# A change to a kernel

A Trainium2 kernel in raw Bass for eight cores. Each change is traced through the code before it is run; then its result is given, and at the end why.

## The inputs

From the reference program:

~~~python
kernel_name = 'mk_decoder_preln_d2_seqx_r8_5d44d4'
~~~

The reference program's inputs, by name, type and shape, before any split over the cores:

~~~text
x: float32 [128, 64, 128]
ctx_1024: float32 [128, 64, 128]
L0_attn_Wq: float32 [128, 128]
L0_attn_Wk: float32 [128, 128]
L0_attn_Wv: float32 [128, 128]
L0_attn_Wo: float32 [128, 128]
L0_xattn_igate_w: float32 [8, 384]
L0_xattn_igate_b: float32 [8]
L0_xattn_fgate_w: float32 [8, 384]
L0_xattn_fgate_b: float32 [8]
L0_xattn_ln_scale: float32 [128]
L0_ffn_gate_w: float32 [8, 128]
L0_ffn_W1: float32 [8, 192, 128]
L0_ffn_W2: float32 [8, 128, 96]
L0_ffn_Ws1: float32 [384, 128]
L0_ffn_Ws2: float32 [128, 192]
L1_attn_ln_gamma: float32 [128]
L1_attn_ln_beta: float32 [128]
L1_attn_Wq: float32 [128, 128]
L1_attn_bq: float32 [128]
L1_attn_Wk: float32 [128, 128]
L1_attn_bk: float32 [128]
L1_attn_Wv: float32 [128, 128]
L1_attn_bv: float32 [128]
L1_attn_Wo: float32 [128, 128]
L1_attn_bo: float32 [128]
L1_xattn_Wq: float32 [128, 128]
L1_xattn_bq: float32 [128]
L1_xattn_Wk: float32 [128, 128]
L1_xattn_bk: float32 [128]
L1_xattn_Wv: float32 [128, 128]
L1_xattn_bv: float32 [128]
L1_xattn_Wo: float32 [128, 128]
L1_xattn_bo: float32 [128]
L1_ffn_wg1: float32 [128, 32]
L1_ffn_bg1: float32 [32]
L1_ffn_wg2: float32 [32, 40]
L1_ffn_bg2: float32 [40]
L1_ffn_We: float32 [20, 128, 128]
L1_ffn_be: float32 [20, 128]
~~~

## The kernel

This version passes the check below. Parts that the changes do not touch are left out, as marked.

~~~python
import concourse.bass as bass
from concourse import mybir
from contextlib import ExitStack
fp32 = mybir.dt.float32
bf16 = mybir.dt.bfloat16
ALU = mybir.AluOpType
ACT = mybir.ActivationFunctionType
AX = mybir.AxisListType
CORES = 8
P = 128
SEQ = 64
BPT = P // SEQ
D = 128
LN_EPS = 1e-5
TG = 2
NB = TG * BPT
TOK = TG * P
# ... lines 18 to 22 left out
class Bank:
    def __init__(self, ap):
        self.ap, self.left = ap, None
    def claim(self, pe):
        if self.left:
            pe.wait_ge(*self.left)
class Idle:
    def __init__(self, g):
        self.zeros, self.set = g.sb("idle_zeros", [P, P], bf16), g.sem("idle_set")
    def setup_pool(self, pool):
        pool.memset(self.zeros[:, :], 0.0).then_inc(self.set, 1)
    def work(self, pe, bank, count):
# ... lines 35 to 41 stand in the diff
        self.now = None
    def use(self, act, name):
        if self.now != name:
            act.preload_act_table_set(name)
        self.now = name
class LayerNorm:
    def __init__(self, g, name, tiles, by_pool=(), twice=False):
        self.eps, self.tables, self.by_pool, self.twice = g.ln_eps, g.tables, by_pool, twice
        self.roots_of = 2 if twice else 1
        if by_pool:
            self.v, self.halves = (g.sb(f"{name}_{k}", [P, self.roots_of, TG]) for k in ("shifted", "halves"))
# ... lines 53 to 59 left out
    def setup_pool(self, pool):
        if self.by_pool:
            pool.memset(self.halves[:, :, :], -0.5).then_inc(self.halves_set, 1)
# ... lines 63 to 69 left out
    def roots(self, act, first):
        q = slice(first, first + TG)
# ... lines 72 to 81 left out
    def powers(self, pool, first, call):
        q = slice(first, first + TG)
# ... lines 84 to 91 left out
        pool.tensor_tensor(self.rstd[:, :, q], v[:, :, :], self.halves[:, :, :], ALU.pow).then_inc(self.root_step, 1)
# ... lines 93 to 102 left out
def linear_attention(g):
    HD = 8
    NH = D // HD
    KVW = D + NH
    EVERY = 2
    NORM, PROJECT, ROPE, SUMS, OUT, WEIGH, FINAL, ADD = 1, 2, 3, 4, 5, 6, 7, 8
    N = g.tiles // TG
    BY_DVE = 2
    s = Stage()
    ln = LayerNorm(g, "la_ln", g.tiles)
    wqkv, wo, rope_c, rope_s, kv_mask = (g.c[k] for k in ("la_wqkv", "la_wo", "rope_c", "rope_s", "kv_mask"))
    xn = g.sb("la_xn", [P, TG, D])
    xnT = g.sb("la_xnT", [D, TOK])
# ... lines 116 to 131 stand in the diff
     qT_done, o_done, den_step, at_done, atT_ready, atT_done, y_done, x_new) = (
        g.sem("la_" + k) for k in (
            "ones_set", "xn_done", "xnT_ready", "xnT_done", "qkv_done", "rope_ab", "rope_sum", "v_done", "qk_done",
            "kv_sum", "kvm_done", "qT_ready", "qT_done", "o_done", "den_step", "at_done", "atT_ready", "atT_done",
            "y_done", "x_new"))
    s.x_ready = lambda j: (x_new, j + 1)
    s.added = lambda j: EVERY * j + ADD
# ... lines 139 to 149 stand in the diff
                ln.wait_roots(engine, j)
                if j >= 1:
                    engine.wait_ge(xnT_ready, j)
                for k in range(TG):
                    engine.tensor_scalar(xn[:, k, :], g.x[:, TG * j + k, :], ln.mean(TG * j + k), ln.scale(TG * j + k),
                                         ALU.subtract, ALU.mult).then_inc(xn_done, 1)
    def pe(pe, t):
        for j in group(t, PROJECT):
            if j == 1:
                g.idle.work(pe, qkv_b[0], 6)
            pe.wait_ge(xnT_done, j + 1)
# ... lines 161 to 167 stand in the diff
            pe.wait_ge(qk_done, j + 1)
            qT_b.claim(pe)
            for k in range(TG):
# ... lines 171 to 186 stand in the diff
            y_b.claim(pe)
            for k in range(TG):
                mm = pe.matmul(y_ps[:, D * k:D * k + D], atT[:, P * k:P * k + P], wo[:, :], start=True, stop=True)
            mm.then_inc(y_done, 1)
            y_b.left = (x_new, j + 1)
        for j in group(t, NORM):
            pe.wait_ge(xn_done, TG * j + TG)
            xnT_b.claim(pe)
            for k in range(TG):
                mm = pe.transpose(xnT_ps[:, P * k:P * k + P], xn[:, k, :], g.ident[:, :])
# ... lines 197 to 203 stand in the diff
            for k in range(TG):
                for h in range(BPT):
                    r = slice(SEQ * h, SEQ * h + SEQ)
                    mm = pe.matmul(o_ps[r, k, :], qT[:, P * k + SEQ * h:P * k + SEQ * h + SEQ], kvm[:, k, h, :], start=True, stop=True)
            mm.then_inc(o_done, 1)
            o_b.left = (at_done, j + 1)
        for j in group(t, WEIGH):
            g.idle.work(pe, y_b, 4 if j == N - 1 else 0)
            pe.wait_ge(at_done, j + 1)
            y_b.claim(pe)
# ... lines 214 to 216 left out
            y_b.left = (atT_done, j + 1)
    def act(act, t):
        for j in group(t, FINAL):
# ... lines 220 to 222 left out
            act.activation(atT[:, :], y_ps, ACT.Copy).then_inc(atT_done, 1)
        for j in group(t, OUT):
# ... lines 225 to 227 left out
            act.activation(qT[:, :], qT_ps, ACT.Copy).then_inc(qT_done, 1)
        for j in group(t, SUMS):
# ... lines 230 to 232 left out
            act.activation(qk[:, :, :], ra[:, :, :], ACT.Relu).then_inc(qk_done, 1)
# ... lines 234 to 236 left out
            ln.roots(act, TG * j)
        for j in group(t, NORM):
            act.wait_ge(xnT_ready, j + 1)
            if j >= 1:
# ... lines 241 to 253 stand in the diff
            pool.wait_ge(rope_ab, 2 * j + 2)
            av = ra[:, :, :].rearrange("p t (n two) -> p (t n) two", two=2)
            bv = rb[:, :, :].rearrange("p t (n two) -> p (t n) two", two=2)
            pool.tensor_tensor(av, av, bv[:, :, ::-1], ALU.add).then_inc(rope_sum, 1)
    def dve(dve, t):
# ... lines 259 to 262 left out
        for j in group(t, WEIGH):
# ... lines 264 to 266 left out
            dve.tensor_scalar(den[:, :, :], o_ps[:, :, D:KVW], 1e-6, None, ALU.add).then_inc(den_step, 1)
# ... lines 268 to 270 left out
            dve.tensor_tensor(at[:, :, :].rearrange("p t (h e) -> p t h e", h=NH),
                              o_ps[:, :, 0:D].rearrange("p t (h e) -> p t h e", h=NH),
                              den[:, :, :].unsqueeze(3).to_broadcast([P, TG, NH, HD]), ALU.mult).then_inc(at_done, 1)
# ... lines 274 to 277 left out
        for j in group(t, ROPE):
# ... lines 279 to 283 left out
            for to, angles in ((ra, rope_c), (rb, rope_s)):
                dve.tensor_tensor(to[:, :, :], qkv_ps[:, :, 0:2 * D], angles[:, :].unsqueeze(1).to_broadcast([P, TG, 2 * D]),
                                  ALU.mult).then_inc(rope_ab, 1)
        for j in group(t, OUT):
# ... lines 288 to 290 left out
            dve.tensor_tensor(kvm[:, :, :, :], kv_ps, kv_mask[:, :].unsqueeze(1).unsqueeze(1).to_broadcast([D, TG, BPT, KVW]),
                              ALU.mult).then_inc(kvm_done, 1)
    s.pe, s.act, s.pool, s.dve, s.setup_pool = pe, act, pool, dve, setup_pool
    return s
def mlstm(g, x_ready):
    N = g.tiles // TG
    NH, HD = 8, 16
    HP = NH // 2
    VW = HD + 1
    GW = 32
# ... lines 301 to 304 left out
    EVERY = 4
    EXP, WEIGH, VALUES, LAST = 1, 1, 2, 4
# ... lines 307 to 311 left out
    causal = g.sb("ml_causal16", [P, SEQ], bf16)
# ... lines 313 to 320 left out
    ones, zeros = g.sb("ml_ones", [P, SEQ]), g.sb("ml_zeros", [P, SEQ])
    f_abs, f_min, cs, gg, cm, floor = (g.sb("ml_" + k, [P, SEQ]) for k in ("f_abs", "f_min", "cs", "gg", "cm", "floor"))
# ... lines 323 to 326 left out
    ln, ln_h = LayerNorm(g, "ml_ln", g.tiles), LayerNorm(g, "ml_lnh", TG, by_pool=[N - 1])
    row_b, out_b = g.main[0:NB], g.main[4:6]
# ... lines 329 to 331 left out
    s_all = g.main_all[:, 0:HP, 0:TOK].rearrange("p h (b t) -> p h b t", b=NB)
    e_all = g.main_all[:, 0:NB, TOK:TOK + HP * SEQ]
# ... lines 334 to 337 left out
    (consts_set, vB_set, casts_done, q_done, qT_in_ps, kT_in_ps, qT_done, kT_done, kE_done, vB_done, gates_ready, f_step,
     gate_step, argL_done, argR_done, scores_ready, exps_done, c_done, fl_ready, fl_done, pv_done, den_step, h_done, hn_done, x_new) = (
        g.sem("ml_" + k) for k in (
            "consts_set", "vB_set", "casts_done", "q_done", "qT_in_ps", "kT_in_ps", "qT_done", "kT_done", "kE_done", "vB_done",
            "gates_ready", "f_step", "gate_step", "argL_done", "argR_done", "scores_ready", "exps_done", "c_done", "fl_ready", "fl_done",
            "pv_done", "den_step", "h_done", "hn_done", "x_new"))
# ... lines 344 to 348 left out
    def prepared(t, step):
        steps = lambda j: FIRST_STEPS if j == 0 else SECOND_STEPS if j == 1 else STEPS
        return [j for j in range(N) if t == EVERY * j - steps(j)[step]]
    def group(t, lag):
        return only((t - lag) // EVERY, N) if (t - lag) % EVERY == 0 else ()
    def tile(t, lag):
        return [(j, k) for k in range(TG) for j in group(t, lag + k)]
    def setup_pool(pool):
        ln_h.setup_pool(pool)
        pool.memset(ones[:, :], 1.0).then_inc(consts_set, 1)
        pool.memset(zeros[:, :], 0.0).then_inc(consts_set, 1)
# ... lines 360 to 365 left out
    def pool(pool, t):
        if t == EVERY * (N - 1) + LAST + 1:
            ln_h.powers(pool, 0, N - 1)
        for j in prepared(t, "args"):
# ... lines 370 to 372 left out
            pool.tensor_tensor(argL[:, j % 2, :, :], gg[:, :].unsqueeze(1).to_broadcast([P, 2, SEQ]),
                               m_par[:, :].unsqueeze(2).to_broadcast([P, 2, SEQ]), ALU.mult).then_inc(argL_done, 1)
            pool.wait_ge(gate_step, j * 6 + 5)
            pool.tensor_tensor(argR[:, j % 2, :, :], cm[:, :].unsqueeze(1).to_broadcast([P, HP, SEQ]),
                               m_hp[:, :].unsqueeze(2).to_broadcast([P, HP, SEQ]), ALU.mult).then_inc(argR_done, 1)
            pool.wait_ge(argR_done, j + 1)
        for j in prepared(t, "masks"):
# ... lines 380 to 384 left out
            for h2 in range(2):
                pool.tensor_tensor(kE[:, j % 2, :, h2, :], by_row(kT[:, :]), m_h2[:, h2:h2 + 1].unsqueeze(2).to_broadcast([D, NB, SEQ]),
                                   ALU.mult).then_inc(kE_done, 1)
            pool.wait_ge(kE_done, 2 * j + 2)
        for j in prepared(t, "values"):
# ... lines 390 to 392 left out
            if j >= 2:
                pool.wait_ge(pv_done, TG * (j - 1))
            for h2 in range(2):
                r = slice(SEQ * h2, SEQ * h2 + SEQ)
# ... lines 397 to 400 left out
    def act(act, t):
# ... lines 402 to 425 left out
        for j in prepared(t, "q_copy"):
# ... lines 427 to 429 left out
            act.activation(qT[:, j % 2, :], qT_ps, ACT.Copy).then_inc(qT_done, 1)
        for j in prepared(t, "k_copy"):
# ... lines 432 to 435 left out
            act.activation(kT[:, :], kT_ps, ACT.Copy).then_inc(kT_done, 1)
# ... lines 437 to 441 left out
    def pe(pe, t):
        for j in group(t, 0):
# ... lines 444 to 458 left out
            for b in range(NB):
                r = slice(GW * b, GW * b + GW)
                pe.matmul(e_ps[b], argL[r, u, :, :], ones_hp[r, :, :], start=False, stop=False,
                          tile_position=(GW * b, 0), skip_group_check=True)
            pe.wait_ge(argR_done, j + 1)
            for b in range(NB):
                r = slice(GW * b, GW * b + GW)
                mm = pe.matmul(e_ps[b], ones_h2[r, :, :], argR[r, u, :, :], start=False, stop=True,
                               tile_position=(GW * b, 0), skip_group_check=True)
# ... lines 468 to 470 left out
        for j, k in tile(t, VALUES):
# ... lines 472 to 482 left out
            mm.then_inc(pv_done, 1)
# ... lines 484 to 495 left out
        for j in prepared(t, "gates"):
# ... lines 497 to 502 left out
            for gate, to in ((1, f_ps), (0, i_ps)):
                for b in range(NB):
                    pe.matmul(to[GW * b:GW * b + GW, :], wg[:, 0, gate, :], qT[:, j % 2, SEQ * b:SEQ * b + SEQ], start=True, stop=False,
                              tile_position=(0, GW * b), skip_group_check=True)
                for b in range(NB):
                    mm = pe.matmul(to[GW * b:GW * b + GW, :], wgc[:, gate, :], kT[:, SEQ * b:SEQ * b + SEQ], start=False, stop=True,
                                   tile_position=(0, GW * b), skip_group_check=True)
# ... lines 510 to 526 left out
    def normalise(dve, j):
        o = g.main_all[:, 4:6, 0:NH * VW].rearrange("p t (h v) -> p t h v", v=VW)
        sums = o[:, :, :, HD]
        dve.wait_ge(pv_done, TG * j + TG)
# ... lines 531 to 540 left out
        dve.tensor_tensor(h[:, j % 2, :, :].rearrange("p t (h e) -> p t h e", h=NH), o[:, :, :, 0:HD],
                          den[:, :, :].unsqueeze(3).to_broadcast([P, TG, NH, HD]), ALU.mult).then_inc(h_done, 1)
    def dve(dve, t):
        for j in group(t, WEIGH):
            dve.wait_ge(exps_done, j + 1)
            if j >= 1:
                dve.wait_ge(pv_done, TG * j)
# ... lines 548 to 563 left out
        for j in prepared(t, "stats"):
            dve.wait_ge(*x_ready(j))
            ln.statistics(dve, group_rows(g, j))
            if j == 0:
                dve.wait_ge(g.mid, 16)
                dve.tensor_copy(causal[:, :], causal32[:, :]).then_inc(casts_done, 1)
# ... lines 570 to 578 left out
        for j in prepared(t, "scans"):
# ... lines 580 to 596 left out
            dve.tensor_tensor_scan(cm[:, :], zeros[:, :], gg[:, :], -1e30, ALU.add, ALU.max).then_inc(gate_step, 1)
# ... lines 598 to 600 left out
            dve.tensor_tensor(floor[:, :], cs[:, :], cm[:, :], ALU.add).then_inc(gate_step, 1)
    s.pe, s.act, s.pool, s.dve, s.setup_pool = pe, act, pool, dve, setup_pool
    return s
def router(g, name, hidden, x_ready, warm):
    if hidden:
        ROOTS, NORM, TURN, COPY, HIDDEN, GELU, LOGITS, BEST, EXP, SECOND, WEIGHTS = 0, 1, 1, 2, 2, 3, 3, 4, 4, 5, 6
    else:
        ROOTS, NORM, TURN, COPY, LOGITS, BEST, EXP, SECOND, WEIGHTS = 1, 2, 3, 4, 5, 6, 7, 7, 8
    N, EVERY = g.tiles // TG, 4
# ... lines 610 to 612 left out
    E = 20 if hidden else 8
# ... lines 614 to 687 left out
    def act_first(act, t):
        for j in group(t, COPY):
            act.wait_ge(tr_ready, j + 1)
            act.activation(xT[:, TOK * j:TOK * j + TOK], tr_ps, ACT.Copy).then_inc(xT_done, 1)
# ... lines 692 to 724 left out
    def dve(dve, t):
# ... lines 726 to 734 left out
        for b in block(t, BEST):
            dve.wait_ge(lg_ready, b + 1)
            if hidden:
                dve.tensor_tensor(lg[:, :, :], lg_ps, bg2.unsqueeze(1).to_broadcast([P, BT, E]), ALU.add).then_inc(lg_done, 1)
# ... lines 739 to 753 left out
def silu_experts(g, router, x_ready):
    N, E, UNITS = g.tiles // TG, 8, 8
    SILU, HIDDEN, WEIGHT, WEIGH, DOWN, HB = 1, 2, 3, 4, 5, 4
# ... lines 757 to 760 left out
    UP = 3
# ... lines 762 to 768 left out
    hid = g.sb("se_hid", [P, HB, TOK])
    hw = g.sb("se_hw", [P, 2, TOK])
    yT = g.sb("se_yT", [D, TOK])
    up_b, b_b, out_b = g.main[0:UP], g.main[3:5], g.main[5]
    f0 = g.front[0]
    rw_ps = f0.ap[0:E + 1, 0:TOK]
    turn_b = lambda k: f0 if k < N - 1 else out_b
# ... lines 776 to 781 left out
    ALL = N * UNITS
# ... lines 783 to 788 left out
    def group(t, lag):
        return only((t - lag) // UNITS, N) if (t - lag) % UNITS == 0 else ()
    def act(act, t):
        for k in range(3):
            if t == CASTS[k]:
# ... lines 794 to 796 left out
                act.activation(sel[PARTS[k], :, :], sel32, ACT.Copy).then_inc(casts_done, 1)
        for k in group(t, OUT):
# ... lines 799 to 801 left out
            act.activation(yT[:, :], out_ps, ACT.Copy).then_inc(yT_done, 1)
# ... lines 803 to 808 left out
        for k in group(t, 0):
            act.wait_ge(cleared, 3)
            act.wait_ge(rwT_ready, k + 1)
            act.activation(rw[PARTS[0], k % 2, :], rw_ps, ACT.Copy).then_inc(rw_part, 1)
        for k in group(t, 1):
            act.wait_ge(rw_part, k * 4 + 2)
            act.activation(rw[PARTS[1], k % 2, :], rest[:, :], ACT.Copy).then_inc(rw_part, 1)
    def pe(pe, t):
        for n in only(t, ALL):
            k, unit = n // UNITS, n % UNITS
            bank = up_b[n % UP]
# ... lines 820 to 823 left out
            bank.claim(pe)
            for half in range(2):
                mm = pe.matmul(bank.ap[:, TOK * half:TOK * half + TOK], w1[:, half, unit, :], xT[:, TOK * k:TOK * k + TOK],
                               start=True, stop=True)
            mm.then_inc(up_ready, 1)
            bank.left = (hid_done, n + 1)
        for k in group(t, 0):
# ... lines 831 to 833 left out
            f0.claim(pe)
# ... lines 835 to 837 left out
            f0.left = (rw_part, k * 4 + 2)
        for n in only(t - WEIGHT, ALL):
            k, unit = n // UNITS, n % UNITS
            bank = b_b[n % 2]
            if n == 0:
                pe.wait_ge(casts_done, 3)
            if unit == 0:
                g.idle.work(pe, bank, 5 if k == N - 1 else 0)
                pe.wait_ge(rw_part, k * 4 + 4)
            bank.claim(pe)
            pe.matmul(bank.ap[:, 0:TOK], sel[:, unit, :], rw[:, k % 2, :], start=True, stop=True).then_inc(b_ready, 1)
            bank.left = (hw_done, n + 1)
        for n in only(t - DOWN, ALL):
            k, unit = n // UNITS, n % UNITS
            pe.wait_ge(hw_done, n + 1)
            if unit == 0:
                out_b.claim(pe)
            mm = pe.matmul(out_ps, w2[:, unit, :], hw[:, n % 2, :], start=(unit == 0), stop=(unit == UNITS - 1))
            mm.then_inc(part_done, 1)
            if unit == UNITS - 1:
                out_b.left = (yT_done, k + 1)
        for k in group(t, OUT):
            pe.wait_ge(yT_done, k + 1)
            turn_b(k).claim(pe)
# ... lines 862 to 864 left out
            turn_b(k).left = (x_new, k + 1)
    def dve(dve, t):
# ... lines 867 to 870 left out
        for n in only(t - HIDDEN, ALL):
            dve.wait_ge(silu_done, n + 1)
            if n >= HB:
                dve.wait_ge(hw_done, n - HB + 1)
            dve.tensor_tensor(hid[:, n % HB, :], up_b[n % UP].ap[:, 0:TOK], act_g[:, n % 2, :], ALU.mult).then_inc(hid_done, 1)
        for n in only(t - WEIGH, ALL):
# ... lines 877 to 880 left out
            dve.tensor_tensor(hw[:, n % 2, :], b_b[n % 2].ap[:, 0:TOK], hid[:, n % HB, :], ALU.mult).then_inc(hw_done, 1)
# ... lines 882 to 889 left out
def softmax_attentions(g, x_ready):
    G, M, HD = 4, 4, 8
    H, W = G * M, M * SEQ
    HB, VW = H // 2, HD + 1
    OWN = g.tiles // TG
    GROUPS, PAIRS, PPG = 2 * OWN, 2 * g.tiles, TG
    GH = G // 2
    HALF = GH * W
    PREP, PAUSE = 8, 3
    MAX, EXP, TURN, VALUES = 1, 2, 3, 5
    WEIGH, FINAL, ADD = 9, 10, 11
    SCALE = 1.0 / HD ** 0.5
    s = Stage()
    causal = lambda j: j < OWN
# ... lines 904 to 909 stand in the diff
    wqk = {n: v["wqk"] for n, v in W_.items()}
    m_member = W_["sa"]["cols"][:, 8:12]
    rope, cm32 = g.c["at_rope"], g.c["at_causal"]
    ln = LayerNorm(g, "at_ln", 2 * g.tiles, by_pool=(0, 1), twice=True)
    base = g.sb("at_base", [P, 2, TG])
    cm = g.sb("at_cm16", [P, SEQ], bf16)
# ... lines 916 to 919 left out
    ra = g.sb("at_ra", [D, 2, 2, TOK])
    rb = g.sb("at_rb", [D, 2, TOK])
    km = g.sb("at_km", [D, 2, NB, M, SEQ])
    VBS = 3
    vB = g.sb("at_vB", [P, VBS, NB, HB, 2 * VW])
    nm = g.sb("at_nm", [P, 2, G, M])
    prob = g.sb("at_prob", [P, 2, G, W])
    pT = g.sb("at_pT", [P, 2, 2, HALF])
    rden = g.sb("at_rden", [P, TG, H])
    at = g.sb("at_at", [P, TG, D])
    atT = g.sb("at_atT", [D, TOK])
    s_b, pT_b, at_b = g.main[0:4], g.main[4], g.main[5]
    f0, f1 = g.front
    scores = lambda half: g.main_all[:, GH * half:GH * half + GH, 0:W].rearrange("p g (m k) -> p g m k", m=M)
    o_ps = at_b.ap[:, 0:PPG * H * VW].rearrange("p (t n) -> p t n", t=PPG)
    o_heads = o_ps.rearrange("p t (h v) -> p t h v", v=VW)
    y_ps = f1.ap[:, 0:TOK]
    (casts_done, bias_ready, ybias_done, setup_done, an_done, r_step, base_done, x_based, aT_ready, aT_done,
     qk_ready, qk_out, qk2_ready, rb_done, rope_done, v_ready, vB_done, mask_done, km_done, s_ready, nm_done, sub_done, exp_done,
     pT_ready, pT_done, pv_done, rden_done, at_done, at_turned, atT_done,
     y_ready, x_new) = (g.sem("at_" + k) for k in (
        "casts_done", "bias_ready", "ybias_done", "setup_done", "an_done", "r_step", "base_done",
        "x_based", "aT_ready", "aT_done", "qk_ready", "qk_out", "qk2_ready", "rb_done", "rope_done", "v_ready", "vB_done",
        "mask_done", "km_done", "s_ready", "nm_done", "sub_done", "exp_done", "pT_ready", "pT_done", "pv_done", "rden_done", "at_done", "at_turned",
        "atT_done", "y_ready", "x_new"))
    SET = 3
    s.x_ready = lambda j: (x_new, OWN + j + 1)
    before = lambda j: x_ready(j) if causal(j) else (x_new, j - OWN + 1)
    by_row = lambda m: m.rearrange("p (b s) -> p b s", b=NB)
# ... lines 949 to 954 stand in the diff
    other = lambda t, lag: [j for j in group(t, lag) if not causal(j)]
    def measured(t):
        return [j for j in group(t, -PREP) if j not in ln.by_pool] + [j for j in group(t, -PREP - 1) if j in ln.by_pool]
    def q_k_done(j):
        return (rope_done, 2 * j + 2) if causal(j) else (qk_out, 2 * j + 2)
    def setup_pool(pool):
# ... lines 961 to 963 left out
        for half in range(2):
            ones = vB[SEQ * half:SEQ * half + SEQ, :, :, :, VW * half + HD:VW * half + VW]
            pool.memset(ones, 1.0).then_inc(setup_done, 1)
        pool.wait_ge(setup_done, SET)
    def pool(pool, t):
# ... lines 969 to 971 left out
        for j in own(t, -1) + other(t, -2):
            pool.wait_ge(*q_k_done(j))
            if j >= 2:
                pool.wait_ge(s_ready, 2 * PPG * (j - 1))
            for m in range(M // 2, M):
                pool.tensor_tensor(km[:, j % 2, :, m, :], by_row(ra[:, j % 2, 1, :]),
                                   m_member[:, m:m + 1].unsqueeze(2).to_broadcast([D, NB, SEQ]), ALU.mult).then_inc(mask_done, 1)
        for j in own(t, -2):
            for k in range(2):
                pool.wait_ge(rb_done, 2 * j + 1 + k)
                pool.tensor_tensor(ra[:, j % 2, k, :], ra[:, j % 2, k, :], rb[:, k, :], ALU.add).then_inc(rope_done, 1)
        for j in group(t, -5):
            if j == 0:
                pool.wait_ge(ybias_done, 2)
            pool.wait_ge(*((base_done, TG * j + TG) if causal(j) else (an_done, TG * j + TG)))
            rows = g.x[:, TG * local(j):TG * local(j) + TG, :]
            pool.tensor_tensor(rows, ybias[:, 0 if causal(j) else 1, :].unsqueeze(1).to_broadcast([P, TG, D]), rows,
                               ALU.add).then_inc(x_based, 1)
    def values_by_member(act, j):
# ... lines 991 to 993 left out
        if j >= VBS:
            act.wait_ge(pv_done, 2 * PPG * (j - VBS + 1))
        v = (f1 if causal(j) else f0).ap[:, 0:TOK]
        for h in range(BPT):
            src = v[SEQ * h:SEQ * h + SEQ, :].rearrange("p (t n two e) -> p t n two e", t=TG, two=2, e=HD)
            for half in range(2):
                dst = vB[SEQ * half:SEQ * half + SEQ, j % VBS, :, :, VW * half:VW * half + HD].rearrange("p (t h) n e -> p t h n e", h=BPT)
                op = act.activation(dst[:, :, h, :, :], src[:, :, :, half, :], ACT.Copy)
        op.then_inc(vB_done, 1)
    def act(act, t):
        for j in group(t, FINAL):
# ... lines 1005 to 1007 left out
            act.activation(atT[:, :], y_ps, ACT.Copy).then_inc(atT_done, 1)
        for j in own(t, 0):
            values_by_member(act, j)
        for j in other(t, -3):
            act.wait_ge(qk_ready, j + 1)
            act.wait_ge(s_ready, 2 * PPG * (j - 1))
            for k in range(2):
                act.activation(ra[:, j % 2, k, :], f1.ap[:, TOK * k:TOK * k + TOK], ACT.Identity,
                               bias=W_["xa"]["cols"][:, k:k + 1]).then_inc(qk_out, 1)
        for k, half in halves(t, EXP):
            g.tables.use(act, Tables.EXP_LN)
            act.wait_ge(sub_done, 2 * k + half + 1)
            p = prob[:, k % 2, GH * half:GH * half + GH, :]
            act.activation(p, p, ACT.Exp, scale=SCALE).then_inc(exp_done, 1)
        for k, half in halves(t, TURN):
            act.wait_ge(pT_ready, 2 * k + half + 1)
            if k >= 2:
                act.wait_ge(pv_done, 2 * (k - 2) + half + 1)
            act.activation(pT[:, k % 2, half, :], pT_b.ap, ACT.Copy).then_inc(pT_done, 1)
        for j in group(t, -5):
# ... lines 1028 to 1030 left out
            if causal(j):
                cols = W_["sa"]["cols"]
                act.activation(acT[:, 0, :], f0.ap[:, 0:TOK], ACT.Identity, bias=cols[:, 6:7], scale=cols[:, 5:6]).then_inc(aT_done, 1)
            else:
                act.activation(acT[:, :, :], f0.ap.rearrange("p (k n) -> p k n", k=2), ACT.Copy).then_inc(aT_done, 1)
        for j in own(t, -1) + other(t, -2):
            act.wait_ge(*q_k_done(j))
            if j >= 2:
                act.wait_ge(s_ready, 2 * PPG * (j - 1))
            for m in range(M // 2):
                op = act.activation(km[:, j % 2, :, m, :], by_row(ra[:, j % 2, 1, :]), ACT.Copy, scale=m_member[:, m:m + 1])
# ... lines 1042 to 1047 left out
    def pe(pe, t):
        if t == -PREP - 1:
            pe.wait_ge(casts_done, 3)
            f1.claim(pe)
# ... lines 1052 to 1054 left out
            f1.left = (ybias_done, 2)
        for k, half in halves(t, TURN):
            g.idle.work(pe, pT_b, 1)
            pe.wait_ge(exp_done, 2 * k + half + 1)
            pT_b.claim(pe)
            for c in range(4):
                gr, pr = GH * half + c // 2, c % 2
# ... lines 1062 to 1088 stand in the diff
            f0.claim(pe)
            for k in range(TG):
                mm = pe.transpose(f0.ap[:, P * k:P * k + P], an[:, k, :], g.ident[:, :])
            if not causal(j):
                if j == OWN:
# ... lines 1094 to 1097 left out
            f0.left = (aT_done, j + 1)
        for j in own(t, -1) + other(t, -4):
            bank = f1 if causal(j) else f0
            pe.wait_ge(aT_done, j + 1)
            bank.claim(pe)
            for k in range(TG):
                mm = pe.matmul(bank.ap[:, D * k:D * k + D], acT[:, 0 if causal(j) else 1, P * k:P * k + P], W_[name(j)]["wv"],
                               start=True, stop=True)
            mm.then_inc(v_ready, 1)
            bank.left = (vB_done, j + 1)
        for j in group(t, -4):
            n = name(j)
            pe.wait_ge(aT_done, j + 1)
            f1.claim(pe)
            pe.matmul(f1.ap[:, 0:TOK], wqk[n][:, 0, :], acT[:, 0, :], start=True, stop=True)
            pe.matmul(f1.ap[:, TOK:2 * TOK], wqk[n][:, 1, :], acT[:, 0 if causal(j) else 1, :], start=True, stop=True).then_inc(qk_ready, 1)
            f1.left = (qk_out, 2 * j + 2)
            if causal(j):
                f0.claim(pe)
                for k in range(2):
# ... lines 1118 to 1136 stand in the diff
            pe.wait_ge(at_done, j + 1)
            f1.claim(pe)
            for k in range(TG):
                mm = pe.transpose(y_ps[:, P * k:P * k + P], at[:, k, :], g.ident[:, :])
            mm.then_inc(at_turned, 1)
            f1.left = (atT_done, j + 1)
        for j in group(t, FINAL):
            pe.wait_ge(atT_done, j + 1)
            f1.claim(pe)
# ... lines 1146 to 1148 left out
            f1.left = (x_new, j + 1)
    def rotate(dve, j, part):
        bank, dst, ready, done = ((f1, ra[:, j % 2], qk_ready, qk_out), (f0, rb, qk2_ready, rb_done))[part]
        dve.wait_ge(ready, j + 1)
        if part == 0 and j >= 2:
            dve.wait_ge(s_ready, 2 * PPG * (j - 1))
        if part == 1 and j >= 1:
            dve.wait_ge(rope_done, 2 * j)
        for k in range(2):
            c = 2 * part + k
            dve.scalar_tensor_tensor(out=by_row(dst[:, k, :]), in0=by_row(bank.ap[:, TOK * k:TOK * k + TOK]),
                                     scalar=W_["sa"]["cols"][:, c:c + 1], in1=rope[:, part, :].unsqueeze(1).to_broadcast([D, NB, SEQ]),
                                     op0=ALU.add, op1=ALU.mult).then_inc(done, 1)
    def dve(dve, t):
        if t == -PREP - 2:
            dve.wait_ge(g.late, 16)
            dve.tensor_copy(cm[:, :], cm32).then_inc(casts_done, 1)
            for k, n in enumerate(("sa", "xa")):
                dve.tensor_copy(bvb[:, k, :], W_[n]["cols"][:, 4:5].to_broadcast([D, P])).then_inc(casts_done, 1)
# ... lines 1168 to 1178 left out
        for j in group(t, WEIGH):
            dve.wait_ge(pv_done, 2 * PPG * (j + 1))
            if j >= 1:
                dve.wait_ge(at_turned, j)
            dve.reciprocal(rden[:, :, :], o_heads[:, :, :, HD]).then_inc(rden_done, 1)
            dve.wait_ge(rden_done, j + 1)
            dve.tensor_tensor(at[:, :, :].rearrange("p t (h e) -> p t h e", h=H), o_heads[:, :, :, 0:HD],
                              rden[:, :, :].unsqueeze(3).to_broadcast([P, TG, H, HD]), ALU.mult).then_inc(at_done, 1)
        for k, half in halves(t, MAX):
            gs = slice(GH * half, GH * half + GH)
            dve.wait_ge(s_ready, 2 * k + half + 1)
            dve.tensor_reduce(nm[:, k % 2, gs, :], scores(half), AX.X, ALU.max).then_inc(nm_done, 1)
            dve.wait_ge(nm_done, 2 * k + half + 1)
            if k >= 2:
                dve.wait_ge(pT_ready, 2 * (k - 2) + half + 1)
            dve.tensor_tensor(prob[:, k % 2, gs, :].rearrange("p g (m k) -> p g m k", m=M), scores(half),
                              nm[:, k % 2, gs, :].unsqueeze(3).to_broadcast([P, GH, M, SEQ]), ALU.subtract).then_inc(sub_done, 1)
        for j in own(t, -3):
            rotate(dve, j, 1)
        for j in group(t, -7):
            mean, r = ln.mv[:, TG * j:TG * j + TG, 0], ln.rstd[:, 0, TG * j:TG * j + TG]
            ln.wait_roots(dve, j)
            if j >= 1:
                dve.wait_ge(aT_ready, j)
            if causal(j):
                dve.tensor_scalar(base[:, 0, :], r, 1.0, None, ALU.add).then_inc(r_step, 1)
                dve.scalar_tensor_tensor(out=base[:, 1, :], in0=mean, scalar=-1.0, in1=r, op0=ALU.mult, op1=ALU.mult).then_inc(r_step, 1)
            for k in range(TG):
                n = TG * j + k
                dve.tensor_scalar(an[:, k, :], g.x[:, TG * local(j) + k, :], ln.mean(n), ln.rstd[:, 1, n:n + 1] if causal(j) else ln.scale(n),
                                  ALU.subtract, ALU.mult).then_inc(an_done, 1)
            if causal(j):
# ... lines 1211 to 1221 left out
def linear_experts(g, router, out_tokens):
    E, C = 20, 4
    CH = E // C
    BY_ACT, BY_DVE = (1, 3), (0, 2, 4)
    N = g.tiles
    EARLY = 3
    PAIR, BIAS, FOLD, ADD = 3, 5, 5, 6
    HURRIED, LAST = N - 2, N - 1
    s = Stage()
    we, be, rw, xT = g.c["le_we"], g.c["le_be"], g.rw["r1"], g.xT["r1"]
    rwT = g.sb("le_rwT", [E, N // TG, TOK])
# ... lines 1233 to 1235 left out
    e_b = lambda n, c: g.main[(CH * n + c) % 4 if n < 2 else c]
    b_b, rwT_b = g.main[5], g.front[1]
# ... lines 1238 to 1240 left out
    def tile(t, lag=0):
        return only((t - lag) // 2, N) if (t - lag) % 2 == 0 else ()
    def group(t, lag):
        return only((t - lag) // (2 * TG), N // TG) if (t - lag) % (2 * TG) == 0 else ()
    def products(t):
        return [(n, c) for n in tile(t) for c in range(EARLY)] + [(n, c) for n in tile(t, 1) for c in range(EARLY, CH)]
    def sync(sp):
        for j in range(N // TG):
            sp.wait_ge(x_new, TG * j + TG)
            sp.dma_start(out_tokens[:, TG * j:TG * j + TG, :], g.x[:, TG * j:TG * j + TG, :]).then_inc(g.stored, 16)
        sp.wait_ge(g.stored, 16 * (N // TG))
    def act(act, t):
        for j in group(t, 4):
            act.wait_ge(rwT_ready, j + 1)
            act.activation(rwT[:, j, :], rwT_b.ap[0:E, 0:TOK], ACT.Copy).then_inc(rwT_done, 1)
        for n, c in products(t - 1):
            if c in BY_ACT:
# ... lines 1258 to 1262 left out
                for e in range(C):
                    d = slice(D * e, D * e + D)
                    op = act.activation(prod[:, n % 2, c, d], e_b(n, c).ap[:, d], ACT.Copy, scale=rw[:, n, C * c + e:C * c + e + 1])
                op.then_inc(act_prod, 1)
    def pe(pe, t):
        for n, c in products(t):
            bank = e_b(n, c)
            if n == 0:
                pe.wait_ge(g.last, 16)
            if n % TG == 0 and c == 0:
                g.idle.work(pe, bank, 8 if n == N - TG else 0)
                pe.wait_ge(*router.xT_ready(n // TG))
            bank.claim(pe)
            pe.matmul(bank.ap, xT[:, P * n:P * n + P], we[:, c, :], start=True, stop=True).then_inc(e_ready, 1)
            bank.left = (act_prod, n * 2 + BY_ACT.index(c) + 1) if c in BY_ACT else (dve_prod, n * 3 + BY_DVE.index(c) + 1)
        for j in group(t, 2):
            pe.wait_ge(*router.rw_ready(j))
            rwT_b.claim(pe)
# ... lines 1281 to 1283 left out
            rwT_b.left = (rwT_done, j + 1)
        for n in tile(t, BIAS):
            pe.wait_ge(rwT_done, n // TG + 1)
            b_b.claim(pe)
            pe.matmul(b_b.ap[:, 0:D], rwT[:, n // TG, P * (n % TG):P * (n % TG) + P], be, start=True, stop=True).then_inc(b_ready, 1)
            b_b.left = (part_done, n + 1)
# ... lines 1290 to 1311 left out
    def dve(dve, t):
# ... lines 1313 to 1321 left out
        for n, c in products(t - 1):
            if c in BY_DVE:
# ... lines 1324 to 1328 left out
                dve.tensor_tensor(prod[:, n % 2, c, :].rearrange("p (e d) -> p e d", e=C),
                                  e_b(n, c).ap.rearrange("p (e d) -> p e d", e=C),
                                  rw[:, n, C * c:C * c + C].unsqueeze(2).to_broadcast([P, C, D]), ALU.mult).then_inc(dve_prod, 1)
# ... lines 1332 to 1364 left out
def unpacked(g, tile, keys, shapes):
    at = 0
    for key in keys:
        shape = shapes[key]
# ... lines 1369 to 1378 left out
def decoder_kernel(nc, w, shapes, x_tokens, ctx_tokens, ctx_rows, out_tokens, tiles):
    g = Stage()
    with ExitStack() as held:
        g.tiles = tiles
        g.sb = lambda name, shape, dt=fp32: held.enter_context(nc.sbuf_tensor(name, shape, dt))
# ... lines 1384 to 1390 left out
        g.ident16 = g.sb("ident16", [P, P], bf16)
# ... lines 1392 to 1396 left out
        psum = held.enter_context(nc.psum_tensor("psum", [P, 8, 512], fp32))
        banks = [Bank(psum[:, k, :]) for k in range(8)]
        g.main_all, g.main, g.front = psum, banks[0:6], banks[6:8]
# ... lines 1400 to 1407 left out
        g.idle = Idle(g)
# ... lines 1409 to 1417 left out
        g.sb = whole
# ... lines 1419 to 1433 left out
        with nc.Block() as blk:
# ... lines 1435 to 1455 left out
            def _(pe):
                pe.wait_ge(g.idle.set, 1)
# ... lines 1458 to 1474 left out
            def _(dve):
                dve.wait_ge(g.first, 16)
                dve.tensor_copy(g.ident16[:, :], g.ident).then_inc(ident16_done, 1)
# ... lines 1478 to 1517 left out
def laid_out(inputs):
# ... lines 1519 to 1545 left out
    for name, src, extra in (("sa", "L1_attn", True), ("xa", "L1_xattn", False)):
        wq, wk = i[src + "_Wq"], i[src + "_Wk"]
        bq, bk = i[src + "_bq"], i[src + "_bk"]
        qk = [wq, wk] + ([wq[:, partner], wk[:, partner]] if extra else [])
# ... lines 1550 to 1590 left out
~~~

## The check

Each version is built for the chip and then run in the instruction-level simulator with its race detector on. The run must end, and the outputs must be finite and agree with the reference within bounds. A version can fail by a data race, a semaphore race, a deadlock, NaN or inf, wrong values, a read of memory that it has not written, or a refusal by the build. The simulator fills memory that was never written with NaN and refuses most reads of bytes that still belong to an earlier tile. The race detector takes semaphore waits and drains, with what follows from them, as order. Queue order serves between TensorE's matmuls and transposes, except in the row-tile case below; on another engine it does not order a compute instruction's write after an earlier compute instruction's read, whatever the distance. It also counts as data races, when nothing orders them, two engines on one PSUM bank and 32-partition quadrant, reads included; two matmuls from different row tiles of one tiling mode into one bank and quadrant; and two Pool instructions in which different Q7 cores both read or both write the same 16 partitions, the cores being counted from each operand's start partition. A wait on an engine's compute instruction covers its earlier compute instructions. Most reads of SBUF or PSUM bytes last written under another tensor's name are refused, padding included.

## Change 1, to the kernel above

~~~diff
--- before.py
+++ after.py
@@ -35,7 +35,7 @@
         if count:
             bank.claim(pe)
         for _ in range(count):
-            pe.matmul(bank.ap, self.zeros[:, :], self.zeros[:, :].unsqueeze(1).to_broadcast([P, 4, P]), start=True, stop=True)
+            pe.matmul(bank.ap, self.zeros[:, :], self.zeros[:, :].unsqueeze(1).to_broadcast([P, bank.ap.shape[-1] // P, P]), start=True, stop=True)
 class Tables:
     EXP_LN, SILU, GELU = "natural_log_exp_and_others", "silu_and_others", "gelu_and_others"
     def __init__(self):
@@ -116,16 +116,16 @@
     ra = g.sb("la_ra", [P, TG, 2 * D])
     rb = g.sb("la_rb", [P, TG, 2 * D])
     qk = g.sb("la_qk", [P, TG, 2 * D])
-    vo = g.sb("la_vo", [P, TG, BPT, KVW])
+    vo = g.sb("la_vo", [P, TG, KVW])
     qT = g.sb("la_qT", [D, TOK])
     kvm = g.sb("la_kvm", [D, TG, BPT, KVW])
     den = g.sb("la_den", [P, TG, NH])
     at = g.sb("la_at", [P, TG, D])
     atT = g.sb("la_atT", [D, TOK])
-    qkv_b, kv_b, o_b, y_b = g.main[0:TG], g.main[2:2 + TG], g.main[4], g.main[5]
+    qkv_b, kv_b, o_b, y_b = g.main[0:TG], g.main[2:2 + BPT], g.main[4], g.main[5]
     xnT_b, qT_b = g.front
     qkv_ps = g.main_all[:, 0:TG, 0:3 * D]
-    kv_ps = g.main_all[:, 2:2 + TG, 0:BPT * KVW].rearrange("p t (b n) -> p t b n", b=BPT)
+    kv_ps = g.main_all[:, 2:2 + BPT, 0:TG * KVW].rearrange("p b (t n) -> p t b n", t=TG)
     xnT_ps, qT_ps, y_ps = (b.ap[:, 0:TOK] for b in (xnT_b, qT_b, y_b))
     o_ps = o_b.ap[:, 0:TG * KVW].rearrange("p (t n) -> p t n", t=TG)
     (ones_set, xn_done, xnT_ready, xnT_done, qkv_done, rope_ab, rope_sum, v_done, qk_done, kv_sum, kvm_done, qT_ready,
@@ -139,11 +139,7 @@
     def group(t, lag):
         return only((t - lag) // EVERY, N) if (t - lag) % EVERY == 0 else ()
     def setup_pool(pool):
-        pool.memset(vo[:, :, :, :], 0.0).then_inc(ones_set, 1)
-        pool.wait_ge(ones_set, 1)
-        for b in range(BPT):
-            pool.memset(vo[SEQ * b:SEQ * b + SEQ, :, b, D:KVW], 1.0).then_inc(ones_set, 1)
-        pool.wait_ge(ones_set, 1 + BPT)
+        pool.memset(vo[:, :, D:KVW], 1.0).then_inc(ones_set, 1)
     def normalise(engine, t, groups):
         for j in group(t, NORM):
             if j in groups:
@@ -161,7 +157,7 @@
             for k in range(TG):
                 qkv_b[k].claim(pe)
                 mm = pe.matmul(qkv_ps[:, k, :], xnT[:, P * k:P * k + P], wqkv[:, :], start=True, stop=True)
-                qkv_b[k].left = (v_done, BPT * (j + 1))
+                qkv_b[k].left = (v_done, j + 1)
             mm.then_inc(qkv_done, 1)
         for j in group(t, SUMS):
             g.idle.work(pe, qT_b, 4 if j == N - 1 else 0)
@@ -171,16 +167,20 @@
                 mm = pe.transpose(qT_ps[:, P * k:P * k + P], qk[:, k, 0:D], g.ident[:, :])
             mm.then_inc(qT_ready, 1)
             qT_b.left = (qT_done, j + 1)
-            pe.wait_ge(v_done, BPT * (j + 1))
+            pe.wait_ge(v_done, j + 1)
             if j == 0:
-                pe.wait_ge(ones_set, 1 + BPT)
-            for k in range(TG):
-                kv_b[k].claim(pe)
-                mm = pe.matmul(kv_ps[:, k, :, :], qk[:, k, D:2 * D], vo[:, k, :, :], start=True, stop=True)
-                kv_b[k].left = (kvm_done, j + 1)
+                pe.wait_ge(ones_set, 1)
+            for b in range(BPT):
+                kv_b[b].claim(pe)
+            for k in range(TG):
+                for b in range(BPT):
+                    r = slice(SEQ * b, SEQ * b + SEQ)
+                    mm = pe.matmul(kv_ps[:, k, b, :], qk[r, k, D:2 * D], vo[r, k, :], start=True, stop=True, tile_position=(SEQ * b, 0))
             mm.then_inc(kv_sum, 1)
+            for b in range(BPT):
+                kv_b[b].left = (kvm_done, j + 1)
         for j in group(t, FINAL):
-            g.idle.work(pe, y_b, 2)
+            g.idle.work(pe, y_b, 1)
             pe.wait_ge(atT_done, j + 1)
             if j == 0:
                 pe.wait_ge(g.early, 16 * g.EARLY)
@@ -197,7 +197,7 @@
             mm.then_inc(xnT_ready, 1)
             xnT_b.left = (xnT_done, j + 1)
         for j in group(t, OUT):
-            g.idle.work(pe, o_b, 2)
+            g.idle.work(pe, o_b, 2 if j == N - 1 else 0)
             pe.wait_ge(qT_done, j + 1)
             pe.wait_ge(kvm_done, j + 1)
             o_b.claim(pe)
@@ -241,13 +241,10 @@
                 act.wait_ge(qkv_done, j)
             act.activation(xnT[:, :], xnT_ps, ACT.Copy).then_inc(xnT_done, 1)
         for j in group(t, ROPE):
-            act.wait_ge(ones_set, 1 + BPT)
             act.wait_ge(rope_ab, 2 * j + 2)
             if j >= 1:
                 act.wait_ge(kv_sum, j)
-            for h in range(BPT):
-                r = slice(SEQ * h, SEQ * h + SEQ)
-                act.activation(vo[r, :, h, 0:D], qkv_ps[r, :, 2 * D:3 * D], ACT.Copy).then_inc(v_done, 1)
+            act.activation(vo[:, :, 0:D], qkv_ps[:, :, 2 * D:3 * D], ACT.Copy).then_inc(v_done, 1)
     def pool(pool, t):
         normalise(pool, t, range(BY_DVE, N))
         for j in group(t, ROPE):
@@ -904,6 +901,7 @@
     name = lambda j: "sa" if causal(j) else "xa"
     starts = [2 * PPG * j + (0 if causal(j) else PAUSE) for j in range(GROUPS)]
     half_at = {starts[k // PPG] + 2 * (k % PPG) + half: (k, half) for k in range(PAIRS) for half in range(2)}
+    pair_at = {starts[k // PPG] + 2 * (k % PPG): k for k in range(PAIRS)}
     s.ticks = starts[-1] + 2 * PPG
     s.added = lambda j: starts[OWN + j] + ADD
     W_ = {n: {k: g.c[f"{n}_{k}"] for k in ("wqk", "wv", "wo", "bo", "cols")} for n in ("sa", "xa")}
@@ -949,6 +947,8 @@
     local = lambda j: j % OWN
     def halves(t, lag):
         return (half_at[t - lag],) if t - lag in half_at else ()
+    def pair(t, lag):
+        return (pair_at[t - lag],) if t - lag in pair_at else ()
     def group(t, lag):
         return (starts.index(t - lag),) if t - lag in starts else ()
     own = lambda t, lag: [j for j in group(t, lag) if causal(j)]
@@ -1062,27 +1062,28 @@
                 mm = pe.transpose(pT_b.ap[:, P * c:P * c + P], prob[:, k % 2, gr, P * pr:P * pr + P], g.ident[:, :])
             mm.then_inc(pT_ready, 1)
             pT_b.left = (pT_done, 2 * k + half + 1)
-        for k, half in halves(t, 0):
+        for k in pair(t, 0):
             j = k // PPG
             u = j % 2
-            if k % PPG == 0 and half == 0:
+            if k % PPG == 0:
                 g.idle.work(pe, s_b[0], 3 if j < 3 else 0)
                 pe.wait_ge(km_done, j + 1)
                 pe.wait_ge(mask_done, M // 2 * (j + 1))
-            for gr in range(GH * half, GH * half + GH):
+            for gr in range(G):
                 s_b[gr].claim(pe)
-                if causal(j):
+            if causal(j):
+                for gr in range(G):
                     pe.matmul(s_b[gr].ap[:, 0:W], g.ident16[:, :], cm[:, :].unsqueeze(1).to_broadcast([P, M, SEQ]),
                               start=True, stop=False, skip_group_check=True)
-            for gr in range(GH * half, GH * half + GH):
+            for gr in range(G):
                 f = slice(M * HD * gr, M * HD * gr + M * HD)
                 for i in range(BPT):
                     b = k % PPG * BPT + i
                     mm = pe.matmul(s_b[gr].ap[SEQ * i:SEQ * i + SEQ, 0:W], ra[f, u, 0, SEQ * b:SEQ * b + SEQ], km[f, u, b, :, :],
                                    start=not causal(j), stop=True, tile_position=(M * HD * gr, SEQ * i), skip_group_check=True)
-            mm.then_inc(s_ready, 1)
-            for gr in range(GH * half, GH * half + GH):
-                s_b[gr].left = (sub_done, 2 * k + half + 1)
+            mm.then_inc(s_ready, 2)
+            for gr in range(G):
+                s_b[gr].left = (sub_done, 2 * k + gr // GH + 1)
         for j in group(t, -6):
             g.idle.work(pe, f0, 4 if j < 3 else 0)
             pe.wait_ge(an_done, TG * j + TG)
@@ -1118,19 +1119,19 @@
                     mm = pe.matmul(f0.ap[:, TOK * k:TOK * k + TOK], wqk[n][:, 2 + k, :], acT[:, 0, :], start=True, stop=True)
                 mm.then_inc(qk2_ready, 1)
                 f0.left = (rb_done, 2 * j + 2)
-        for k, half in halves(t, VALUES):
+        for k in pair(t, VALUES):
             j = k // PPG
-            pe.wait_ge(pT_done, 2 * k + half + 1)
-            if k % PPG == 0 and half == 0:
+            pe.wait_ge(pT_done, 2 * k + 2)
+            if k % PPG == 0:
                 pe.wait_ge(vB_done, j + 1)
                 at_b.claim(pe)
-            for c in range(HB // 2):
-                n = HB // 2 * half + c
+            for n in range(HB):
+                half, c = n // (HB // 2), n % (HB // 2)
                 for i in range(BPT):
                     q = slice(SEQ * i, SEQ * i + SEQ)
                     mm = pe.matmul(o_ps[q, k % PPG, 2 * VW * n:2 * VW * n + 2 * VW], pT[:, k % 2, half, P * c + SEQ * i:P * c + SEQ * i + SEQ],
                                    vB[:, j % VBS, k % PPG * BPT + i, n, :], start=True, stop=True, tile_position=(0, SEQ * i))
-            mm.then_inc(pv_done, 1)
+            mm.then_inc(pv_done, 2)
             at_b.left = (at_done, j + 1)
         for j in group(t, WEIGH):
             g.idle.work(pe, f1, 5 if j == GROUPS - 1 else 0)
~~~

### Trace

1. Hunks in order.
 - `Idle.work`: broadcast count becomes `bank.ap.shape[-1] // P`.
 - `linear_attention`: `vo` loses its BPT axis. `kv_b`/`kv_ps` are now banks 2..3 indexed by b, with t inside.
 - `setup_pool`: one memset, `ones_set` reaches 1.
 - PE PROJECT: `left` becomes `(v_done, j + 1)`.
 - PE SUMS: K=64 matmuls with `tile_position=(SEQ*b, 0)`; waits on `v_done` and `ones_set` are rescaled.
 - Idle counts for `y_b` and `o_b` shrink.
 - ACT ROPE: one copy, without the `ones_set` wait.
 - `softmax_attentions`: `pair_at` and `pair` are added. Scores and VALUES go once per pair, with `then_inc(s_ready, 2)` and `then_inc(pv_done, 2)`.

2. Idle. A bank is `psum[:, k, :]` of `[P, 8, 512]`, so the last dimension is 512 and 512 // 128 = 4. The moving operand is [128, 4, 128] as before. With count 0, `if count:` skips the claim, but `o_b.claim(pe)` still stands after the waits in OUT. This closes.

3. Who writes `vo` before its first read? Columns 128..143 come from `pool.memset(vo[:, :, D:KVW], 1.0)`, columns 0..127 from ACT. The two ranges are disjoint, so the lost ACT wait on `ones_set` ordered only the old zero fill against the copy. PE at j=0 waits `ones_set` 1, and one increment exists. Later ACT rewrites wait `kv_sum, j`, which covers the matmuls reading `vo`. No byte of `vo[:, k, :]` is left unwritten.

4. `v_done` counts. There is one increment per j. At j=0, PE SUMS waits 1, and PROJECT at j=1 claims banks 0,1 with `(v_done, 1)`. At the last j=N-1 the wait is N, and N increments exist. Does that claim also cover DVE's rope reads of banks 0,1? ACT waits `rope_ab, 2*j + 2` before its copy, so yes. No other printed line waits on `v_done`; the ones left out cannot be checked.

5. Kv matmuls: do two row tiles meet in one bank? For k=0: b=0 writes bank 2 columns 0..143 from rows 0..63, and b=1 writes bank 3 columns 0..143 from rows 64..127. For k=1: columns 144..287 of the same banks, from the same row tiles. So bank 2 receives row tile 0 only and bank 3 row tile 64 only. 288 fp32 fit in 512. The second `start=True` in a bank clears bits, not data, as the Trainium skill's PSUM page states, and neither group accumulates afterwards, so the k=0 sums survive.

6. Legality and values. The stationary is `qk[r, k, D:2*D]`, [64, 128], giving 128 output partitions. The moving operand is `vo[r, k, :]`, [64, 144]. Both start at partition 0 or 64, matching the tile row. The former zero blocks made each b sum only over its own 64 rows; now K is those rows, so the product is the same. The view `p b (t n) -> p t b n` has shape [128, 2, 2, 144], equal to `kvm`, and DVE writes `kvm[:, k, h, :]` with h the row block, as OUT reads it.

7. Reuse of banks 2,3. Both are claimed before the first product, and after the loop both get `(kvm_done, j + 1)`. `kv_sum` sits on the last matmul, while earlier ones include the other row tile. A wait on an engine's compute instruction covers its earlier compute instructions, and the skill's TensorE page has matmuls ending in program order across tiles. DVE's read of bank 2 is therefore behind all products, given its left-out wait on `kv_sum`.

8. Scores, the pairs. `pair_at` keys are starts and starts+2, the half-0 ticks. Pair 0: `s_b[0..3]` are claimed, four identity products go out when causal, then 8 tiles. Row tile 32*gr writes only bank gr, in column halves by i, as the operands' starts demand. `s_ready` becomes 2. DVE waits 1 for half 0 and 2 for half 1, both met. A middle pair k=3 takes it from 6 to 8; waits are 7 and 8. The last pair, PAIRS-1, reaches 2*PAIRS. Waits of form `2 * PPG * (j - 1)` are whole pairs.

9. Bank release. `left` is `2*k + gr // GH + 1`: gr 0,1 give 2k+1, and gr 2,3 give 2k+2. DVE's two subtractions read banks 0,1 and 2,3 in that order. Each bank is released by its own reader.

10. Could claiming banks 2,3 early close a cycle? At tick T, pair k waits `sub_done` 2k, which DVE issues at its tick T (half 1 of k-1, MAX lag 1). That step needs `s_ready` 2k, from PE at T-2, and `pT_ready` for pair k-3, from PE at about T-2. Ahead of it on DVE is WEIGH, which needs `pv_done` of a group whose last VALUES is now at start+7 while WEIGH is at start+9, and `at_turned` of the earlier group. None needs PE at T or later. ADD comes one tick after FINAL. The claim is tighter by a tick but acyclic in the printed lines.

11. At group 0 the claim of banks 2,3 also moves one tick ahead. `left` holds the last user in issue order, so the data order remains. The offsets between stages are left out.

12. VALUES. HB = 8; n=0..3 gives half 0, c 0..3, and n=4..7 gives half 1, c 0..3. The old `n = 4*half + c` is the same mapping, and P*c stays under HALF=512. `pT_done, 2*k + 2` comes from ACT's half 1, tick pair+4, one before PE's pair+5. PE's transposes for that half claim `pT_b` on half 0 at the same distance as before. ACT's rewrite of `pT[:, k % 2]` waits `pv_done` 2(k-2)+half+1; a jump to 2(k-2)+2 meets both. At k=2 the waits are 1 and 2, after pair 0 gave 2.

13. `at_b`: the claim at group j waits `at_done, j`, issued by DVE at the same tick (start+9) and needing PE only up to start+7. WEIGH waits `pv_done` 4(j+1); two pairs give 4 per group. The numbers agree.

14. Is an increment of 2 on a matmul legal? The Trainium skill's overview says compute semaphores go by 1, which leaves a doubt about the build. `then_inc` takes the amount as an argument, and nothing printed limits it for TensorE. One engine alone raises each of these semaphores, so no wait can be met by competing increments. The refusal stays possible rather than shown.

15. Weighing. No fault follows from the printed lines. The riskiest new access is the row-tiled pair of kv products; bank 2+b per row tile b, with both claims on `kvm_done`, closes it. The remaining risks are the increment by 2 and the earlier claim of banks 2,3. The forecast is a pass.

Verdict before the run: it passes the check (chance of passing: 77 in 100).

### Result

The version passed the check.

## Why change 1 passed

A near version failed with a data race:

~~~text
PsumBankConflict: PSUM bank conflict (core 0): DVE READ(psum) and the earlier PE WRITE(psum) both use PSUM bank 0, partitions 0-31, and nothing orders them: the earlier instruction is PE instruction #657 and engine DVE is only synchronized with PE instructions through #652.
Prior Instruction I-1891 :  PE Matmult out=[dt.float32@psum_set+256:[[4096, 128], [1, 256]]] in=[dt.bfloat16@at_cm16_set:[[64, 128], [0, 4], [1, 64]], dt.bfloat16@ident16_set:[[128, 128], [1, 128]]] start_tensor_calc=True stop_tensor_calc=False tile_size=(128, 128) tile_position=(0, 0) 
[cut]
~~~

From that version to this one (the hunks that bear on the fault; one other is left out):

~~~diff
--- before.py
+++ after.py
@@ -927,8 +927,7 @@
     at = g.sb("at_at", [P, TG, D])
     atT = g.sb("at_atT", [D, TOK])
-    pT_b, at_b = g.main[4], g.main[5]
-    s_b = [[Bank(g.main[gr].ap[:, W * u:W * u + W]) for gr in range(G)] for u in range(2)]
+    s_b, pT_b, at_b = g.main[0:4], g.main[4], g.main[5]
     f0, f1 = g.front
-    scores = lambda k, half: g.main_all[:, GH * half:GH * half + GH, W * (k % 2):W * (k % 2) + W].rearrange("p g (m k) -> p g m k", m=M)
+    scores = lambda half: g.main_all[:, GH * half:GH * half + GH, 0:W].rearrange("p g (m k) -> p g m k", m=M)
     o_ps = at_b.ap[:, 0:PPG * H * VW].rearrange("p (t n) -> p t n", t=PPG)
     o_heads = o_ps.rearrange("p t (h v) -> p t h v", v=VW)
@@ -1067,17 +1066,13 @@
             j = k // PPG
             u = j % 2
-            banks = s_b[k % 2]
-            if k == 0:
-                for gr in range(G):
-                    g.main[gr].claim(pe)
             if k % PPG == 0:
-                g.idle.work(pe, banks[0], 6 if j < 3 else 0)
+                g.idle.work(pe, s_b[0], 3 if j < 3 else 0)
                 pe.wait_ge(km_done, j + 1)
                 pe.wait_ge(mask_done, M // 2 * (j + 1))
             for gr in range(G):
-                banks[gr].claim(pe)
+                s_b[gr].claim(pe)
             if causal(j):
                 for gr in range(G):
-                    pe.matmul(banks[gr].ap, g.ident16[:, :], cm[:, :].unsqueeze(1).to_broadcast([P, M, SEQ]),
+                    pe.matmul(s_b[gr].ap[:, 0:W], g.ident16[:, :], cm[:, :].unsqueeze(1).to_broadcast([P, M, SEQ]),
                               start=True, stop=False, skip_group_check=True)
             for gr in range(G):
@@ -1085,9 +1080,9 @@
                 for i in range(BPT):
                     b = k % PPG * BPT + i
-                    mm = pe.matmul(banks[gr].ap[SEQ * i:SEQ * i + SEQ, :], ra[f, u, 0, SEQ * b:SEQ * b + SEQ], km[f, u, b, :, :],
+                    mm = pe.matmul(s_b[gr].ap[SEQ * i:SEQ * i + SEQ, 0:W], ra[f, u, 0, SEQ * b:SEQ * b + SEQ], km[f, u, b, :, :],
                                    start=not causal(j), stop=True, tile_position=(M * HD * gr, SEQ * i), skip_group_check=True)
             mm.then_inc(s_ready, 2)
             for gr in range(G):
-                banks[gr].left = g.main[gr].left = (sub_done, 2 * k + gr // GH + 1)
+                s_b[gr].left = (sub_done, 2 * k + gr // GH + 1)
         for j in group(t, -6):
             g.idle.work(pe, f0, 4 if j < 3 else 0)
~~~

The change sends a pair's scores for all four groups in one go, so PE can reach the refill of banks 0 to 3 while DVE may still be at the previous pair. The line most easily broken is `s_b[gr].claim(pe)` with `s_b[gr].left = (sub_done, 2 * k + gr // GH + 1)`. Before pair 1, PE waits for `sub_done` 1 on banks 0 and 1 and for 2 on banks 2 and 3. DVE has then finished both its reads of each bank.

The near version split each bank into two `Bank` objects, `W * u:W * u + W`. Pair k claimed `s_b[k % 2]`, last used by pair k-2; for pair 1 those objects had no `left` at all. It kept `g.main[gr].left` up to date, but claimed those objects only at `k == 0`. The message shows a PE write at `psum_set+256`, the odd half of bank 0, from the `ident16`/`at_cm16` product. The DVE read in bank 0, partitions 0-31, is likely of the even pair's `scores(k, half)`; its text is cut. DVE was synchronized only through PE #652, the write is #657.

The columns are disjoint, yet the deciding rule, in the check, the message and the Trainium skill's PSUM page, goes by bank and quadrant.

On a chip. No chip run of this version is shown, and a pass in the simulator leaves that open.

The trace in hindsight. The forecast was right. Step 9 decided it, with step 8: the release 2k+1 for groups 0 and 1 and 2k+2 for 2 and 3, with one claim for the whole bank. Step 15 ranked the row-tiled kv products as riskiest; the near run puts a failure at the score banks, which step 9 had already closed. The result settles step 14's doubt about increments of 2 for this check, and the stage-offset doubt of step 11 and the cycle of step 10. Steps 7, 10 and 11 leaned on left-out lines: DVE's `kv_sum` wait, parts of the DVE tick and the stage offsets.

To carry over. When matmul outputs are batched or double-buffered within PSUM, check that the wait before each write covers the other engine's last read anywhere in that bank and quadrant, not just in the same columns.
